# A change to a kernel

A Trainium2 kernel in raw Bass for eight cores. Each change is traced through the code before it is run; then its result is given, and at the end why.

## The inputs

From the reference program:

~~~python
kernel_name = 'mk_seq_preln_d1_jaxref_2048_50e964'
def setup_inputs(seed: int = 0):
    np.random.seed(seed)
    _w = jnp.asarray
    def _L0_attn_setup():
        import jax, jax.numpy as jnp
        import numpy as np
        EPS = 1e-06
        def rms_norm(x, weight):
            xf = x.astype(jnp.float32)
            normed = xf * jax.lax.rsqrt(jnp.mean(xf * xf, axis=-1, keepdims=True) + EPS)
            return normed.astype(x.dtype) * weight
        B, S, E = (2, 4096, 2048)
        H, D, M = (16, 128, 1024)
        key = jax.random.key(seed)
        ks = jax.random.split(key, 8)
        std = 0.02
        return {'query_input': jax.random.normal(ks[0], (B, S, E), dtype=jnp.float32), 'W_in': jax.random.normal(ks[1], (H * D, E), dtype=jnp.float32) * std, 'W_q': jax.random.normal(ks[2], (D, D), dtype=jnp.float32) * std, 'W_k': jax.random.normal(ks[3], (D, D), dtype=jnp.float32) * std, 'W_v': jax.random.normal(ks[4], (D, D), dtype=jnp.float32) * std, 'stored_patterns': jax.random.normal(ks[5], (H, M, D), dtype=jnp.float32) * std, 'norm_query_w': jnp.ones((E,), dtype=jnp.float32), 'norm_retrieved_w': jnp.ones((H * D,), dtype=jnp.float32), 'beta': jnp.asarray(1.0, dtype=jnp.float32)}
    _L0_attn_in = _L0_attn_setup()
    def _L0_ffn_setup():
        import jax, jax.numpy as jnp
        import numpy as np
        HIDDEN = 2048
        INTER = 8192
        B, S = (4, 1024)
        def _qmatmul(x, w_int8, scale):
            y = jnp.einsum('bsh,ho->bso', x, w_int8.astype(x.dtype))
            return y * scale
        key = jax.random.key(seed)
        ks = jax.random.split(key, 7)
        x = jax.random.normal(ks[0], (B, S, HIDDEN), dtype=jnp.float32)
        w_gate = jax.random.randint(ks[1], (HIDDEN, INTER), -128, 128, dtype=jnp.int32).astype(jnp.int8)
        w_up = jax.random.randint(ks[2], (HIDDEN, INTER), -128, 128, dtype=jnp.int32).astype(jnp.int8)
        w_down = jax.random.randint(ks[3], (INTER, HIDDEN), -128, 128, dtype=jnp.int32).astype(jnp.int8)
        s_gate = jax.random.uniform(ks[4], (INTER,), dtype=jnp.float32) * 0.02 + 0.001
        s_up = jax.random.uniform(ks[5], (INTER,), dtype=jnp.float32) * 0.02 + 0.001
        s_down = jax.random.uniform(ks[6], (HIDDEN,), dtype=jnp.float32) * 0.02 + 0.001
        return {'x': x, 'w_gate': w_gate, 'w_up': w_up, 'w_down': w_down, 's_gate': s_gate, 's_up': s_up, 's_down': s_down}
    _L0_ffn_in = _L0_ffn_setup()
    _d = {
        "L0_attn_query_input": _L0_attn_in["query_input"],
        "L0_attn_W_in": _L0_attn_in["W_in"],
        "L0_attn_W_q": _L0_attn_in["W_q"],
        "L0_attn_W_k": _L0_attn_in["W_k"],
        "L0_attn_W_v": _L0_attn_in["W_v"],
        "L0_attn_stored_patterns": _L0_attn_in["stored_patterns"],
        "L0_attn_norm_query_w": _L0_attn_in["norm_query_w"],
        "L0_attn_norm_retrieved_w": _L0_attn_in["norm_retrieved_w"],
        "L0_attn_beta": _L0_attn_in["beta"],
        "L0_ffn_w_gate": _L0_ffn_in["w_gate"],
        "L0_ffn_w_up": _L0_ffn_in["w_up"],
        "L0_ffn_w_down": _L0_ffn_in["w_down"],
        "L0_ffn_s_gate": _L0_ffn_in["s_gate"],
        "L0_ffn_s_up": _L0_ffn_in["s_up"],
        "L0_ffn_s_down": _L0_ffn_in["s_down"],
    }
    _x0 = _d["L0_attn_query_input"]
    _d["L0_attn_query_input"] = jax.random.normal(jax.random.fold_in(jax.random.key(seed), 1), (2, 4096, 2048), dtype=_x0.dtype)
    del _x0
    return _d
~~~

## The kernel

This version passes the check below. Parts that the changes do not touch are left out, as marked.

~~~python
import numpy as np
from contextlib import ExitStack
import concourse.bass as bass
import concourse.mybir as mybir
# ... lines 5 to 10 stand in the diff
AF = mybir.ActivationFunctionType
ALU = mybir.AluOpType
NCORE = 8
T = 1024
NT = 8
HT = 512
E = 2048
EC = 16
H = 16
D = 128
M = 1024
MC = 8
II = 8192
IC = 64
NQ = 4
# ... lines 26 to 28 left out
O_V = 32768
VW = 130
O_ET = 66048
O_PJ = 82432
# ... lines 33 to 47 stand in the diff
        self.n = 0
        self.ops = []
        self.seen = {}
    def wait(self, *toks):
        for tok in toks:
            if tok is None:
                continue
            sem, val = tok
            if self.seen.get(id(sem), 0) >= val:
                continue
            self.seen[id(sem)] = val
            self.ops.append(lambda En, s=sem, v=val: En.wait_ge(s, v))
    def do(self, fn, *toks):
        self.wait(*toks)
        self.ops.append(fn)
    def tick(self, fn, *toks):
        self.wait(*toks)
        self.n += 1
        self.ops.append(lambda En, fn=fn, s=self.sem: fn(En).then_inc(s, 1))
        return (self.sem, self.n)
class Slot:
    def __init__(self, sem):
        self.sem = sem
        self.n = 0
    def dma(self, lane, dst, src, *toks):
        lane.wait(*toks)
        self.n += 16
        lane.ops.append(lambda En, d=dst, s=src, h=self.sem: En.dma_start(out=d, in_=s).then_inc(h, 16))
        return (self.sem, self.n)
def _build_nc():
    nc = bass.Bass("TRN2", target_bir_lowering=False)
    def din(name, shape, dt):
        return nc.dram_tensor(name, shape, dt, kind="ExternalInput").ap()
# ... lines 81 to 85 left out
    wr_d = din("wr", [128, E], F32)
    sd_d = din("sd", [128, E], F32)
    wg_d = din("wg", [IC, 128, E], I8)
    wu_d = din("wu", [IC, 128, E], I8)
# ... lines 90 to 95 stand in the diff
            return ctx.enter_context(nc.sbuf_tensor(name, [128, cols], dt))
# ... lines 97 to 105 stand in the diff
        nqw = cols[:, 1:1 + EC]
        sgc = cols[:, 1 + EC:1 + EC + IC]
        suc = cols[:, 1 + EC + IC:1 + EC + 2 * IC]
        bsig = sb("bsig_s", 1, F32)
# ... lines 110 to 124 left out
        n2 = sb("n2_s", NT, F32)
        nwa = sb("nwa_s", 8, F32)
        nwb = sb("nwb_s", 8, F32)
        npa = sb("npa_s", 8, F32)
# ... lines 129 to 138 stand in the diff
        act = Lane(sem("act"))
        dve = Lane(sem("dve"))
        pool = Lane(sem("pool"))
        sp = Lane(sem("sp"))
        s_cols = Slot(sem("dcols"))
        s_mats = Slot(sem("dmats"))
        s_sc = Slot(sem("dsc"))
        s_x = [Slot(sem("dx%d" % i)) for i in range(4)]
        s_w = [Slot(sem("dw%d" % i)) for i in range(4)]
        s_pat = [Slot(sem("dp%d" % i)) for i in range(4)]
        s_wr = Slot(sem("dwr"))
# ... lines 150 to 155 stand in the diff
        def bank(b, n=512, at=0):
            return PS[:, b * 512 + at: b * 512 + at + n]
        t_flag = [None]
        def layer(safe):
            bank_free = [[] for _ in range(8)]
            xb = [fv(O_X, 2048), fv(O_X + 8192, 2048), fv(O_A + 16384, 2048), fv(O_A + 24576, 2048)]
            xg = [fv(O_X, 2048), fv(O_X + 8192, 2048), fv(O_PAT, 2048)]
            ns = [bv(O_NS, 2048), bv(O_NS + 4096, 2048)]
            wb = [bv(O_W + i * 4096, 2048) for i in range(4)]
            patb = [bv(O_PAT + i * 2048, 1024) for i in range(4)]
            kT = bv(O_KT, 16384)
            v3 = bv(O_V, H * MC * VW).rearrange("p (g c) -> p g c", c=VW)
            eT = [bv(O_ET + i * 8192, 4096) for i in range(2)]
            pj = [bv(O_PJ + i * 1024, 512) for i in range(2)]
# ... lines 170 to 176 stand in the diff
            t_x = [None] * NT
            t_cols = s_cols.dma(act, cols[:, 0:1 + EC], cols_d[:, 0:1 + EC])
            t_mats = s_mats.dma(pool, mats[:], mats_d)
            for j in range(4):
# ... lines 181 to 191 left out
            w_heads = []
# ... lines 193 to 202 left out
            w_done = {}
# ... lines 204 to 216 left out
                def op(f, e=eng):
                    def run():
                        tok[0] = e.tick(f, tok[0])
                    return run
# ... lines 221 to 239 left out
            def moments(xt, k, mv, i0, i1, *toks):
                st = bns[:, k * 24:(k + 1) * 24]
                dve.wait(*toks)
# ... lines 243 to 250 left out
            nsfree = [None, None]
# ... lines 252 to 266 left out
            def ln_more(j, n):
                i = slice(j, j + n)
                dve.do(lambda En: En.scalar_tensor_tensor(c13[:, i, 1], mv13[:, i, 0], -1.0, r13[:, i, 0],
                                                          ALU.mult, ALU.mult), (dve.sem, dve.n))
# ... lines 271 to 275 left out
            def ln_apply(j, t_nb, parts=1):
                r, c = r1[:, 2 * j:2 * j + 2], c1[:, 4 * j:4 * j + 4]
                w = E // parts
                for i in range(parts):
                    cs = slice(i * w, (i + 1) * w)
                    t_nqs[j] = pool.tick(lambda En, cs=cs: En.tensor_scalar(ns[j % 2][:, cs], xb[j % 4][:, cs], r[:, 1:2],
# ... lines 282 to 293 stand in the diff
                        t = pe.tick(f)
                return pb.rearrange("p (k t) -> p k t", t=128), t
            def nqT_part(j, k0, n, b, eng=dve, between=None):
                pb, t = transposed(b, ns[j % 2], k0, n, t_half.get((j, k0 * 128), t_nqs[j]), t_mats)
                if k0 + n == EC:
                    nsfree[j % 2] = t
                hf, o = j // 4, (j % 4) * 128
# ... lines 301 to 304 left out
                else:
                    act.wait(t)
                    for i in range(n):
                        if between is not None and i == n // 2:
                            between()
                        t = act.tick(lambda En, i=i: En.activation(nqT[hf][:, k0 + i, o:o + 128], pb[:, i, :], AF.Identity,
                                                                   scale=nqw[:, k0 + i:k0 + i + 1]))
                bank_free[b] = [t]
                t_nqT[hf][k0].append(t)
            def first_rows():
                t_s = [None] * 4
# ... lines 316 to 322 left out
                def roots(n):
                    return act.tick(lambda En: En.activation(r13[:, 0:n, 0], mv13[:, 0:n, 1], AF.Sqrt, bias=epc[:, 0:1]),
                                    (dve.sem, dve.n))
                def apply(j):
                    ln_apply(j, ln_shift(j, t_s[j]), 2)
                def turn(n):
                    pe.wait(t_mats)
# ... lines 330 to 343 left out
                t_g = pe.tick(lambda En: En.matmul(bank(7, 128), wk, wq, start=True, stop=True), t_mats)
# ... lines 345 to 375 left out
                proj_tiles(2, 3)
                proj_tiles(3, 4)
                kv(0, 2, dve, 7)
# ... lines 379 to 384 stand in the diff
                jobs = {(1, 0): [first_more], (14, 0): [lambda: ln_more(4, 4)], (11, 0): [load_wr]}
                def at(s, p, f):
                    jobs.setdefault((s, p), []).append(f)
# ... lines 388 to 405 left out
                late = [jobs[k] for k in sorted(jobs)]
                late = [f for fs in late for f in fs]
# ... lines 408 to 418 left out
            def kv(n, c, eng, b=7):
                h = e_heads[n]
                pat = patb[n % 4]
                pe.wait(t_pat[n], tg[0], *bank_free[b])
# ... lines 423 to 449 left out
            def proj(s, k0, k1):
                hf, h = slots[s]
                n = w_index[s]
                if k0 == 0:
                    pe.wait(t_w[n], *bank_free[6])
                w = wb[n % 4]
                for ec in range(k0, k1):
                    if ec % 8 == 0:
                        pe.wait(*t_nqT[hf][ec])
# ... lines 459 to 471 left out
            def proj_tiles(j0, j1):
                pe.wait(t_w[0])
                for ec in range(EC):
                    if ec % 8 == 0:
                        pe.wait(*t_nqT[0][ec][j0:j1])
# ... lines 477 to 483 left out
            def scores(s, p):
                hf, h = slots[s]
                b = 2 * (p % 2)
                pe.wait(t_pj[s], t_kT[h][p // 2], *bank_free[b], *bank_free[b + 1])
# ... lines 488 to 499 left out
            def scores_max(s, p):
# ... lines 501 to 503 left out
                pe.wait(t_pj[s], *t_kT[h], *bank_free[0], *bank_free[1])
# ... lines 505 to 508 left out
                t = dve.tick(lambda En: En.tensor_reduce(warm[:, 0:1], bank(0, 1024), mybir.AxisListType.X, ALU.max),
                             t, (act.sem, act.n))
                t = dve.tick(lambda En: En.tensor_scalar(warm[:, 1:2], warm[:, 0:1], -1.0, None, ALU.mult), t)
                t = act.tick(lambda En: En.activation(scratch, bank(0, 1024), AF.Exp, bias=warm[:, 1:2]),
                             t, (pe.sem, pe.n))
                bank_free[0] = [t]
                bank_free[1] = [t]
                pb, t = transposed(7, scratch, 0, 8, t)
# ... lines 517 to 519 left out
            t_A = [None, None]
            def values(s, j):
                hf, h = slots[s]
                b = 4 + j // 2
                o = (j % 2) * 132
                if j % 2 == 0:
                    pe.wait(*bank_free[b])
                pe.wait(t_exp[s], *t_v[h], t_ones)
# ... lines 528 to 535 left out
                if j % 2 == 1:
# ... lines 537 to 540 left out
                    t = dve.tick(lambda En: En.tensor_tensor(A3[:, j0:j0 + 2, h * 128:(h + 1) * 128], u3[:, :, 0:128],
                                                             r.unsqueeze(2).to_broadcast([128, 2, 128]), ALU.mult),
                                 t, *(t_nqs if hf else t_nqs[:4]))
                    bank_free[b] = [t]
# ... lines 545 to 550 stand in the diff
            def squares(j, c, h0, h1, *toks):
                a, b = h0 * 128, h1 * 128
                t = act.tick(lambda En: En.activation(ns[j % 2][:, 0:b - a], A3[:, j, a:b], AF.Square,
                                                      accum_out=ssq[:, 3 * j + c:3 * j + c + 1]), nsfree[j % 2], *toks)
                nsfree[j % 2] = t
# ... lines 556 to 568 stand in the diff
                plan = []
                tok = {}
                def at(pos, *fs):
                    plan.extend((pos, f) for f in fs)
                q, m = rq[:, j0:j0 + 4], ssm[:, j0:j0 + 4]
                s2 = ssq[:, 3 * j0:3 * j0 + 12].rearrange("p (j c) -> p j c", c=3)
                t_rq = [None]
                def mean():
                    cs = (0, 1, 2) if hf == 0 else (0, 1)
# ... lines 578 to 591 left out
                def weighted(j, c):
                    cs = slice(c * 256, (c + 1) * 256)
                    tok[("w", c % 2)] = pool.tick(lambda En: En.tensor_tensor(aw[c % 2], A3[:, j, cs], wr[:, cs], ALU.mult),
                                                  t_A[hf], t_wr[0], tok.get(("s", c % 2)))
                def summed_w(j, c):
                    x = xg[j % 3]
                    cs = slice(c * 256, (c + 1) * 256)
# ... lines 599 to 603 left out
                def summed(j, c):
                    x = xg[j % 3]
                    cs = slice(c * 512, (c + 1) * 512)
                    t = dve.tick(lambda En: En.scalar_tensor_tensor(
                        t3, A3[:, j, cs], rq[:, j:j + 1], wr[:, cs], ALU.mult, ALU.mult), t_rq[0], t_wr[0], tok.get("t3"))
                    tok["t3"] = dve.tick(lambda En: En.tensor_tensor(x[:, cs], x[:, cs], t3, ALU.add), t_x[j], t)
                    ended(j, c, tok["t3"])
                def ended(j, c, t):
                    tok[(j, c)] = t
                    if c == 3:
                        t_spill[j] = s_spill[j].dma(sp, x1sp_d[j], xg[j % 3], t)
                def stats(j, c):
                    x, st, mv = xg[j % 3], bns[:, (j % 2) * 24:(j % 2) * 24 + 24], mv2[:, 2 * j:2 * j + 2]
                    u = u1[:, 2 * j:2 * j + 1]
                    t = dve.tick(lambda En: En.bn_stats(st[:, c * 6:(c + 1) * 6], x[:, c * 512:(c + 1) * 512]), tok[(j, c)])
# ... lines 619 to 621 left out
                def root(j, n):
# ... lines 623 to 626 left out
                    def shift():
                        t = dve.tick(lambda En: En.scalar_tensor_tensor(n2[:, j:j + n], mv, -1.0, r2[:, j:j + n],
                                                                        ALU.mult, ALU.mult), tok[j][0])
                        for i in range(n):
# ... lines 631 to 637 stand in the diff
                        load_x(j + 3, t_spill[j], t_x1n[j])
                def x1T_of(j, pos):
                    for k, k0 in enumerate((0, 8)):
                        at(pos[k], lambda k0=k0: x1T_part(hf, j, k0, banks[(k0 // 8) % len(banks)]))
# ... lines 642 to 655 left out
                else:
                    for i, j in enumerate(js):
                        p0 = 6 + 6 * i
                        for c in range(4):
                            at(p0 + (0, 0, 2, 2)[c], lambda j=j, c=c: summed(j, c))
                            at(p0 + (3, 3, 4, 4)[c], lambda j=j, c=c: stats(j, c))
# ... lines 662 to 667 stand in the diff
                    hf, h = slots[s]
                    if s == 2:
                        run_all(late)
                    if s == H:
# ... lines 672 to 683 left out
                for hf, eng in ((0, pool), (1, dve)):
                    for _, f in rows_g(hf, [7], eng):
                        f()
            first_rows()
# ... lines 688 to 696 stand in the diff
                    hf, h = slots[s]
                    if s == H:
                        for j in range(3):
# ... lines 700 to 705 stand in the diff
                    for p in range(4):
                        scores(s, p)
                        if s + 1 < NS and p < 2:
# ... lines 709 to 713 left out
                        for f in jobs.get((s, p), ()):
                            f()
                        while side and side[0][0] <= 4 * (s - H - 1) + p:
# ... lines 717 to 787 stand in the diff
                pv_done[0] = (pe.sem, pe.n)
            okb = bv(O_ET + 8192, 128)
            cnt = bv(O_ET + 8448, 1)
            tf = [None]
            def check_rows():
# ... lines 793 to 795 left out
            def check_heads():
# ... lines 797 to 799 left out
                bank_free[7] = [tf[0]]
            def check_all():
                t = pe.tick(lambda En: En.matmul(PS[0:1, 7 * 512:7 * 512 + 1], cnt, v3[:, 0, D:D + 1],
                                                 start=True, stop=True), tf[0], *bank_free[7])
# ... lines 804 to 843 stand in the diff
            pairs = [(q, j) for q in range(NQ) for j in jorder]
            def load_xr(k):
# ... lines 846 to 852 stand in the diff
            def residual(k):
                if k < len(pairs) and k not in t_res:
                    j = pairs[k][1]
                    t_res[k] = act.tick(lambda En: En.activation(xr[k % 8], xr[k % 8], AF.Identity,
                                                                 bias=c1[:, 4 * j + 1:4 * j + 2],
                                                                 scale=c1[:, 4 * j + 2:4 * j + 3]), t_xr[k])
                return t_res.get(k)
            def epilogue(k, t, a, b, out):
                q, j = pairs[k]
                o = ob[k % 8][:, a:b]
                cs = slice(q * 512 + a, q * 512 + b)
# ... lines 864 to 867 left out
                ep[k] = t
                t = out.dma(sp, out_d[j][:, cs], o, t)
                residual(k + 1)
                load_xr(k + 8)
# ... lines 872 to 884 stand in the diff
                        for c in range(4):
                            if j == jorder[-1] and c == 3:
                                wd_done[q * 16 + g] = pe.tick(down(q, g, j, c))
# ... lines 888 to 894 stand in the diff
                            if g == 15 and c == 3:
                                t = pe.tick(down(q, g, j, c))
                            else:
                                pe.do(down(q, g, j, c))
# ... lines 899 to 902 left out
                wd_done[q * 16 + 14] = t
                wd_done[q * 16 + 15] = t
                load_wd(q * 16 + 22)
# ... lines 906 to 912 stand in the diff
            e.wait(t_flag[0])
        fast = [e.ops for e in lanes]
        for e in lanes:
            e.ops = []
            e.wait(*ends)
        outs_slow = layer(True)
        slow = [e.ops for e in lanes]
        def program(i):
            def run(En):
                for f in fast[i]:
                    f(En)
                bad = En.value_load(flag[0:1, 0:1])
                if i == 4:
                    for h, v in outs_fast:
                        En.wait_ge(h, v)
                with En.If(bad != 0):
                    for f in slow[i]:
                        f(En)
                    if i == 4:
                        for h, v in outs_slow:
                            En.wait_ge(h, v)
# ... lines 934 to 953 left out
    B, S, E_ = x.shape
    xt = x.reshape(B * S, E_)
    winT = np.ascontiguousarray(f32(L0_attn_W_in).reshape(H, 128, EC, 128).transpose(0, 3, 2, 1)).reshape(H, 128, E)
    mats = np.ascontiguousarray(np.concatenate(
        [f32(L0_attn_W_k), f32(L0_attn_W_q), f32(L0_attn_W_v).T, np.eye(128, dtype=np.float32)], axis=1))
# ... lines 959 to 967 left out
    wg = np.ascontiguousarray(wg8.reshape(EC, 128, IC, 128).transpose(2, 1, 0, 3)).reshape(IC, 128, E)
    wu = np.ascontiguousarray(wu8.reshape(EC, 128, IC, 128).transpose(2, 1, 0, 3)).reshape(IC, 128, E)
# ... lines 970 to 974 left out
        in_maps.append(dict(shared, x=xs))
    return in_maps, (B, S, E_)
def kernel(**inputs):
    in_maps, (B, S, E_) = _prepare(**inputs)
# ... lines 979 to 982 left out
~~~

## The check

Each version is built for the chip and then run in the instruction-level simulator with its race detector on. The run must end, and the outputs must be finite and agree with the reference within bounds. A version can fail by a data race, a semaphore race, a deadlock, NaN or inf, wrong values, a read of memory that it has not written, or a refusal by the build. The simulator fills memory that was never written with NaN and refuses most reads of bytes that still belong to an earlier tile.

## Change 1, to the kernel above

~~~diff
--- before.py
+++ after.py
@@ -5,6 +5,7 @@
 from concourse.bass_utils import run_bass_kernel_spmd
 F32 = mybir.dt.float32
 BF16 = mybir.dt.bfloat16
+F16 = mybir.dt.float16
 I8 = mybir.dt.int8
 I32 = mybir.dt.int32
 U8 = mybir.dt.uint8
@@ -33,15 +34,19 @@
 O_A = 84480
 O_NS = 117248
 O_PAT = 125440
-O_FUSE = 0
-O_SG = 131072
+O_F = 0
+O_RX = 57344
+O_ST = 65536
+O_S = 76288
 O_NQT = 133632
 O_X = 166400
 O_T3 = 182784
 O_WR = 184832
 O_W = 193024
 ARENA = 209408
-N_HALF = 14
+NP = IC // 2
+NE = 14
+NG = 7
 class Lane:
     def __init__(self, sem):
         self.sem = sem
@@ -90,6 +95,7 @@
     wd_d = din("wd", [NQ, 16, 128, E], I8)
     out_d = nc.dram_tensor("out", [NT, 128, E], F32, kind="ExternalOutput").ap()
     x1sp_d = nc.dram_tensor("x1sp", [NT, 128, E], F32, kind="ExternalOutput").ap()
+    fsp_d = nc.dram_tensor("fsp", [2 * NE, 128, T], BF16, kind="ExternalOutput").ap()
     ctx = ExitStack()
     with ctx:
         def sb(name, cols, dt):
@@ -97,9 +103,11 @@
         AR = sb("arena", ARENA, U8)
         ARb = AR.bitcast(BF16)
         ARf = AR.bitcast(F32)
+        ARh = AR.bitcast(F16)
         mats = sb("mats_s", 512, BF16)
         wk, wq, wvT, ident = [mats[:, i * 128:(i + 1) * 128] for i in range(4)]
         gm = wk
+        ident16 = mats.bitcast(F16)[:, 128:256]
         flag = sb("flag_s", 1, I32)
         cols = sb("cols_s", 1 + EC + 2 * IC, F32)
         beta = cols[:, 0:1]
@@ -129,10 +137,13 @@
         npb = sb("npb_s", 8, F32)
         def bv(off, n):
             return ARb[:, off // 2: off // 2 + n]
+        def hv(off, n):
+            return ARh[:, off // 2: off // 2 + n]
         def fv(off, n):
             return ARf[:, off // 4: off // 4 + n]
         PS = ctx.enter_context(nc.psum_tensor("PS", [128, 4096], F32))
         PSb = PS.bitcast(BF16)
+        PSh = PS.bitcast(F16)
         def sem(name):
             return ctx.enter_context(nc.semaphore(name))
         pe = Lane(sem("pe"))
@@ -150,6 +161,9 @@
         s_spill = [Slot(sem("dsp%d" % i)) for i in range(NT)]
         s_wd = [Slot(sem("dwd%d" % i)) for i in range(8)]
         s_sd = Slot(sem("dsd"))
+        s_raw = [Slot(sem("dr%d" % i)) for i in range(10)]
+        s_st = [Slot(sem("dst%d" % i)) for i in range(8)]
+        s_rl = [Slot(sem("drl%d" % i)) for i in range(NG)]
         s_xg = [Slot(sem("dxg%d" % i)) for i in range(3)]
         s_xr = [Slot(sem("dxr%d" % i)) for i in range(8)]
         s_out = [Slot(sem("dout%d" % i)) for i in range(9)]
@@ -170,7 +184,8 @@
             A = bv(O_A, NT * E)
             A3 = A.rearrange("p (j c) -> p j c", c=E)
             nqT = [bv(O_NQT + hf * 16384, 8192).rearrange("p (ec t) -> p ec t", t=HT) for hf in range(2)]
-            x1T = nqT
+            ns16 = [hv(O_NS, 2048), hv(O_NS + 4096, 2048)]
+            x1T = [hv(O_NQT + hf * 16384, 8192).rearrange("p (ec t) -> p ec t", t=HT) for hf in range(2)]
             t3 = fv(O_T3, 512)
             aw = [fv(O_T3, 256), fv(O_T3 + 1024, 256)]
             wr = fv(O_WR, 2048)
@@ -282,12 +297,12 @@
                                                                             c[:, 0:1], ALU.mult, ALU.add),
                                          t_nb, t_x[j], nsfree[j % 2])
                     t_half[(j, i * w)] = t_nqs[j]
-            def transposed(b, src, k0, n, *toks):
-                pb = PSb[:, b * 1024: b * 1024 + n * 128]
+            def transposed(b, src, k0, n, *toks, ps=PSb, one=ident):
+                pb = ps[:, b * 1024: b * 1024 + n * 128]
                 pe.wait(*bank_free[b], *toks)
                 for i in range(n):
                     f = lambda En, i=i: En.transpose(pb[:, i * 128:(i + 1) * 128],
-                                                     src[:, (k0 + i) * 128:(k0 + i + 1) * 128], ident)
+                                                     src[:, (k0 + i) * 128:(k0 + i + 1) * 128], one)
                     if i < n - 1:
                         pe.do(f)
                     else:
@@ -379,6 +394,7 @@
                 kv(0, 3, act, 4)
             t_r0 = [None]
             def first_more():
+                t_id16[0] = dve.tick(lambda En: En.tensor_copy(ident16, ident), t_mats)
                 t = dve.tick(lambda En: En.reciprocal(r13[:, 0:4, 0], r13[:, 0:4, 0]), t_r0[0])
                 ln_more(0, 4)
             def second_rows():
@@ -545,6 +561,7 @@
                     t_A[hf] = t
             t_spill = [None] * NT
             t_x1T = [[], []]
+            t_id16 = [None]
             t_x1n = [None] * NT
             def load_x(j, *toks):
                 t_x[j] = s_xg[j % 3].dma(sp, xg[j % 3], x_d[j], *toks)
@@ -556,13 +573,69 @@
                 t_ssq[(j, c)] = t
             t_ssq = {}
             def x1T_part(hf, j, k0, b):
-                pb, t = transposed(b, ns[j % 2], k0, 8, t_x1n[j])
+                pb, t = transposed(b, ns16[j % 2], k0, 8, t_x1n[j], t_id16[0], ps=PSh, one=ident16)
                 if k0 == 8:
                     nsfree[j % 2] = t
                 o = (j % 4) * 128
-                t = dve.tick(lambda En: En.tensor_copy(x1T[hf][:, k0:k0 + 8, o:o + 128], pb), t)
+                dst = x1T[hf][:, k0:k0 + 8, o:o + 128]
+                if hf == 0:
+                    t = dve.tick(lambda En: En.tensor_copy(dst, pb), t)
+                else:
+                    t = act.tick(lambda En: En.activation(dst, pb, AF.Copy), t)
                 bank_free[b] = [t]
                 t_x1T[hf].append(t)
+            rawb = [hv(O_W + i * 4096, 2048) for i in range(4)]
+            rawb += [hv(O_A + 16384 + i * 4096, 2048) for i in range(4)]
+            rawb += [hv(O_RX + i * 4096, 2048) for i in range(2)]
+            x00, x01 = x1T[0][:, 0:8], x1T[0][:, 8:16]
+            x10, x11 = x1T[1][:, 0:8], x1T[1][:, 8:16]
+            s1, s2, s4 = [hv(O_S + i * 8192, 4096).rearrange("p (ec t) -> p ec t", t=HT) for i in range(3)]
+            w1 = [hv(O_PAT + m * 2048, 1024) for m in range(2)]
+            w2 = [hv(O_PAT + 4096 + m * 2048, 1024) for m in range(2)]
+            w4 = [hv(O_NS + m * 2048, 1024) for m in range(2)]
+            t_raw = {}
+            raw_free = [[] for _ in range(10)]
+            t_sum = [None]
+            t_ws = {}
+            p_done = {}
+            t_rows = [None]
+            def raw_of(n, m, i):
+                return 4 * ((n + 1) % 2) + 2 * m + i
+            def block(n, m, i, half):
+                return rawb[raw_of(n, m, i)][:, half * 1024:(half + 1) * 1024]
+            def load_raw(n, m, i, *toks):
+                k = raw_of(n, m, i)
+                t_raw[(n, m, i)] = s_raw[k].dma(pool, rawb[k], (wg_d, wu_d)[m][2 * n + i], *raw_free[k], *toks)
+            def sum_tile(j):
+                cs = slice((j % 4) * 128, (j % 4) * 128 + 128)
+                a00, a01, a10, a11, b1, b2, b4 = [v[:, :, cs] for v in (x00, x01, x10, x11, s1, s2, s4)]
+                def op(dst, x, y, alu):
+                    def run():
+                        t_sum[0] = dve.tick(lambda En: En.tensor_tensor(dst, x, y, alu), t_sum[0], *t_x1T[0], *t_x1T[1])
+                    return run
+                return [op(b1, a10, a11, ALU.add), op(b2, b1, a00, ALU.subtract),
+                        op(a10, a00, a10, ALU.subtract), op(b4, a01, b2, ALU.subtract)]
+            def sum1(n, m):
+                t_ws[(1, n, m)] = dve.tick(lambda En: En.tensor_tensor(w1[m], block(n, m, 1, 0), block(n, m, 0, 0),
+                                                                       ALU.subtract),
+                                           t_raw[(n, m, 0)], t_raw[(n, m, 1)], p_done.get((5, n - 1, m)))
+            def sum2(n, m):
+                t_ws[(2, n, m)] = dve.tick(lambda En: En.tensor_tensor(w2[m], block(n, m, 1, 1), w1[m], ALU.subtract),
+                                           t_ws[(1, n, m)], p_done.get((6, n - 1, m)))
+            def sum3(n, m):
+                b = block(n, m, 1, 0)
+                t_ws[(3, n, m)] = pool.tick(lambda En: En.tensor_tensor(b, block(n, m, 1, 1), b, ALU.subtract),
+                                            t_raw[(n, m, 1)], t_ws[(1, n, m)])
+            def sum4(n, m, *toks):
+                t_ws[(4, n, m)] = pool.tick(lambda En: En.tensor_tensor(w4[m], block(n, m, 0, 1), w2[m], ALU.subtract),
+                                            t_raw[(n, m, 0)], t_ws[(2, n, m)], p_done.get((4, n - 1, m)), *toks)
+            def sums_first():
+                dve.wait(t_spill[5], t_x1n[5])
+                for m in range(2):
+                    sum1(0, m)
+                    sum2(0, m)
+                for m in range(2):
+                    sum3(0, m)
             def rows_g(hf, banks, eng):
                 j0 = hf * 4
                 js = [j0 + i for i in range(4)]
@@ -631,7 +704,7 @@
                             tok[j + i] = [t]
                     return shift
                 def x1n(j):
-                    t_x1n[j] = act.tick(lambda En: En.activation(ns[j % 2], xg[j % 3], AF.Identity,
+                    t_x1n[j] = act.tick(lambda En: En.activation(ns16[j % 2], xg[j % 3], AF.Identity,
                                                                  bias=n2[:, j:j + 1], scale=r2[:, j:j + 1]),
                                         tok[j][0], nsfree[j % 2])
                     if j + 3 < NT:
@@ -662,6 +735,10 @@
                         at(p0 + 5, lambda j=j: root(j, 1)())
                         at(p0 + 8, lambda j=j: x1n(j))
                         x1T_of(j, (p0 + 10, p0 + 12))
+                        if j == NT - 1:
+                            at(p0 + 12, sums_first if not safe else (lambda: None))
+                        for f in sum_tile(j):
+                            at(p0 + 12, f)
                 return sorted(plan, key=lambda e: e[0])
             def slow_attention(late, sums):
                 for s in range(NS):
@@ -688,9 +765,11 @@
             def load_late(j):
                 t_x[j] = s_x[j % 4].dma(sp, xb[j % 4], x_d[j], t_nqs[j - 4], t_w[max(t_w)])
             jobs, late, sums = second_rows()
+            v_end = [None]
             if safe:
                 slow_attention(late, sums)
                 side = []
+                v_end[0] = t_A[1]
             else:
                 side = []
                 for s in range(NS):
@@ -700,6 +779,8 @@
                             load_x(j, t_nqs[NT - 1], pat_done[H - 1])
                     if s == H + 1:
                         side = rows_g(0, [7], pool)
+                    if s == H + 10:
+                        v_end[0] = t_A[1]
                     nxt = None
                     if s + 1 < NS and slots[s + 1][0] == 0:
                         nxt = e_heads.index(slots[s + 1][1])
@@ -717,71 +798,18 @@
                             side.pop(0)[1]()
                 assert not side
                 side = rows_g(1, [6, 7], dve)
-            fuse = bv(O_FUSE, IC * T).rearrange("p (ic t) -> p ic t", t=T)
-            items = [(ic, (0,)) for ic in range(N_HALF)] + [(ic, (1,)) for ic in range(N_HALF)]
-            items += [(ic, (0, 1)) for ic in range(N_HALF, IC)]
-            NI = len(items)
-            t_wg = {}
-            up_done = {}
-            t_fuse = [None] * IC
-            sgs = [bv(O_ET, 1024), bv(O_ET + 2048, 1024), bv(O_T3, 1024), bv(O_SG, 1024)]
-            sg_free = [None] * 4
-            def load_gu(i):
-                if i >= NI:
-                    return
-                ic = items[i][0]
-                a, b = (2 * i) % 4, (2 * i) % 4 + 1
-                if i < 2:
-                    n0 = len(w_heads)
-                    f0 = [w_done[n] for n in range(n0 - 4, n0)]
-                else:
-                    f0 = [up_done[i - 2]]
-                t_wg[i] = (s_w[a].dma(pool, wb[a], wg_d[ic], *f0), s_w[b].dma(pool, wb[b], wu_d[ic], *f0))
-            load_gu(0)
-            load_gu(1)
-            def item(i, late=None):
-                ic, hfs = items[i]
-                nh = len(hfs)
-                if nh == 1:
-                    bg = 2 * (i % 2)
-                    bu = bg + 1
-                else:
-                    bg = 4 * (i % 2)
-                    bu = bg + 2
-                wg, wu = wb[(2 * i) % 4], wb[(2 * i) % 4 + 1]
-                for k, (b0, w) in enumerate(((bg, wg), (bu, wu))):
-                    pe.wait(t_wg[i][k])
-                    for n, hf in enumerate(hfs):
-                        pe.wait(*bank_free[b0 + n], *t_x1T[hf])
-                        for hc in range(EC):
-                            f = lambda En, n=n, hf=hf, hc=hc, b0=b0, w=w: En.matmul(
-                                bank(b0 + n), w[:, hc * 128:(hc + 1) * 128], x1T[hf][:, hc, :],
-                                start=(hc == 0), stop=(hc == EC - 1))
-                            if n == nh - 1 and hc == EC - 1:
-                                t = pe.tick(f)
-                            else:
-                                pe.do(f)
-                    if k == 0:
-                        t_g = t
-                        if late is not None:
-                            late()
-                    else:
-                        t_u = t
-                up_done[i] = t_u
-                load_gu(i + 2)
-                z = (i % 2) if i < 2 * N_HALF + 4 else 2 + i % 2
-                sg = sgs[z][:, 0:512 * nh]
-                t_s = act.tick(lambda En: En.activation(sg, bank(bg, 512 * nh), AF.Silu, scale=sgc[:, ic:ic + 1]),
-                               t_g, t_wr[1], sg_free[z], pv_done[0])
-                c0 = hfs[0] * 512
-                t = dve.tick(lambda En: En.scalar_tensor_tensor(fuse[:, ic, c0:c0 + 512 * nh], bank(bu, 512 * nh),
-                                                                suc[:, ic:ic + 1], sg, ALU.mult, ALU.mult), t_u, t_s, t_wr[1])
-                sg_free[z] = t
-                for n in range(nh):
-                    bank_free[bg + n] = [t_s]
-                    bank_free[bu + n] = [t]
-                t_fuse[ic] = t
+            sg_e = [bv(O_ST + 4096 + i * 1024, HT) for i in range(4)]
+            stage = [bv(O_ST + i * 1024, HT) for i in range(8)]
+            p1c = [[fv((2 * n + m) * 2048, HT) for m in range(2)] for n in range(NE)]
+            t_p1 = {}
+            t_it = {}
+            t_st = [None] * 8
+            n_st = [0]
+            t_st_all = []
+            t_fin = [[] for _ in range(NP)]
             pv_done = [None]
+            def put_by(ic, half, k, t):
+                t_st[k] = s_st[k].dma(sp, fsp_d[ic][:, half * HT:(half + 1) * HT], stage[k], t)
             def tail_values():
                 for j in range(4):
                     values(NS - 1, j)
@@ -804,40 +832,216 @@
                 t_flag[0] = dve.tick(lambda En: En.tensor_scalar(flag[0:1, :], PS[0:1, 7 * 512:7 * 512 + 1],
                                                                  float(NT * H * 128), None, ALU.not_equal), t)
                 bank_free[7] = [t_flag[0]]
-            checks = {N_HALF + 1: check_rows, N_HALF + 2: check_heads, N_HALF + 3: check_all}
-            for i in range(NI):
-                if i == 0 and not safe:
-                    item(0, tail_values)
-                else:
-                    if i == N_HALF:
-                        assert not side
-                        t_gend = (dve.sem, dve.n)
-                        act.wait(t_gend, t_spill[5], t_x1n[5])
-                    item(i)
-                    while side and side[0][0] <= 3 * i:
-                        side.pop(0)[1]()
-                    if not safe and i in checks:
-                        checks[i]()
+            checks = {2: check_rows, 3: check_heads, 4: check_all}
+            ring = [(0, 1), (2, 3), (8, 9)]
+            w_last = {n % 4: w_done[n] for n in w_done}
+            def load_item(k):
+                if k < NE:
+                    i = ring[(k + 1) % 3]
+                    if k < 3:
+                        f0 = [v_end[0]] if i[0] == 8 else [w_last[b] for b in i]
+                    else:
+                        f0 = [t_it[k - 3]]
+                    t_it[("w", k)] = [s_raw[b].dma(pool, rawb[b], w[2 * k], *f0) for b, w in zip(i, (wg_d, wu_d))]
+            def product(b, w, x, first, last):
+                for hc in range(8):
+                    f = lambda En, hc=hc: En.matmul(bank(b), w[:, hc * 128:(hc + 1) * 128], x[:, hc, :],
+                                                    start=(first and hc == 0), stop=(last and hc == 7), skip_group_check=not first)
+                    if hc < 7:
+                        pe.do(f)
+                    else:
+                        return pe.tick(f)
+            def item1(k, late=None):
+                for m in range(2):
+                    b = 2 * (k % 3) + m
+                    pe.wait(t_it[("w", k)][m], *bank_free[b], *t_x1T[0])
+                    t = product(b, rawb[ring[(k + 1) % 3][m]][:, 0:1024], x00, True, True)
+                    if m == 0 and late is not None:
+                        late()
+                    t_p1[(k, m)] = act.tick(lambda En, b=b, m=m: En.activation(p1c[k][m], bank(b), AF.Copy), t, pv_done[0])
+            def item2(k):
+                g, u = 2 * (k % 3), 2 * (k % 3) + 1
+                ts = []
+                for m in range(2):
+                    b = 2 * (k % 3) + m
+                    pe.wait(t_p1[(k, m)])
+                    ts.append(product(b, rawb[ring[(k + 1) % 3][m]][:, 1024:2048], x01, False, True))
+                t_it[k] = ts[1]
+                z = k % 4
+                sg = sg_e[z]
+                t_s = act.tick(lambda En: En.activation(sg, bank(g), AF.Silu, scale=sgc[:, 2 * k:2 * k + 1]),
+                               ts[0], t_wr[1], t_it.get(("s", k - 4)))
+                t = dve.tick(lambda En: En.scalar_tensor_tensor(stage[z], bank(u), suc[:, 2 * k:2 * k + 1], sg,
+                                                                ALU.mult, ALU.mult), ts[1], t_s, t_wr[1], t_st[z])
+                t_it[("s", k)] = t
+                bank_free[g] = [t_s]
+                bank_free[u] = [t]
+                put_by(2 * k, 0, z, t)
+            for k in range(3):
+                load_item(k)
+            item1(0, None if safe else tail_values)
+            for k in range(NE):
+                if k + 1 < NE:
+                    item1(k + 1)
+                item2(k)
+                while side and side[0][0] <= 3 * k:
+                    side.pop(0)[1]()
+                load_item(k + 3)
+                if k == NE - 4:
+                    for m in range(2):
+                        for i in range(2):
+                            load_raw(0, m, i, t_rows[0])
+                if not safe and k in checks:
+                    checks[k]()
+            assert not side
+            if safe:
+                sums_first()
+            for i in range(2):
+                raw_free[i] = [t_it[NE - 3]]
+                raw_free[2 + i] = [t_it[NE - 2]]
+            for m, i in ((0, 0), (0, 1), (1, 0), (1, 1)):
+                load_raw(1, m, i)
+            t_gend = (dve.sem, dve.n)
+            xw = [[fv(O_X + m * 6144 + i * 2048, HT) for i in range(3)] for m in range(2)]
+            sgw = [bv(O_X + 12288 + i * 1024, HT) for i in range(4)]
+            x_free = {}
+            sg_free = [None] * 4
+            x_done = t_x1n[5:] + t_spill[5:]
+            act.wait(*x_done)
+            dve.wait(*x_done)
             sdt = fv(O_WR, 2048)
-            wdb = [bv(O_X + i * 4096, 2048) for i in range(3)] + [bv(O_NQT + i * 4096, 2048) for i in range(5)]
-            xr = [fv(O_W + i * 2048, 512) for i in range(8)]
-            ob = [fv(O_X + 12288, 512), fv(O_X + 14336, 512)] + [fv(O_NQT + 20480 + i * 2048, 512) for i in range(6)]
-            h_end = up_done[NI - 1]
-            g_end = t_x1n[5:] + t_spill[5:]
             t_sd = s_sd.dma(sp, sdt, sd_d, t_gend)
-            NG = NQ * 16
+            wdb = [bv(O_A + 16384 + i * 4096, 2048) for i in range(4)] + [bv(O_W + i * 4096, 2048) for i in range(4)]
+            gorder = list(range(NG, 16)) + list(range(NG))
             t_wd = {}
             wd_done = {}
             def load_wd(g):
-                if g < NG and g not in t_wd:
-                    toks = [wd_done.get(g - 8)]
-                    if g < 8:
-                        toks += g_end if g < 3 else [h_end]
-                    t_wd[g] = s_wd[g % 8].dma(pool, wdb[g % 8], wd_d[g // 16, g % 16], *toks)
-            for g in range(8):
+                if g < NQ * 16 and g not in t_wd:
+                    toks = [wd_done[g - 8]] if g >= 8 else [(pe.sem, pe.n)]
+                    t_wd[g] = s_wd[g % 8].dma(pool, wdb[g % 8], wd_d[g // 16, gorder[g % 16]], *toks)
+            def pair(n):
+                early = n < NE
+                if early:
+                    order = ((6, 0), (5, 0), (6, 1), (5, 1), (7, 0), (3, 0), (7, 1), (3, 1), (4, 0), (4, 1))
+                    ahead = {(6, 1): [(sum1, 0)], (5, 1): [(sum1, 1)], (7, 0): [(sum2, 0)], (3, 0): [(sum2, 1)]}
+                else:
+                    order = ((1, 0), (1, 1), (5, 0), (5, 1), (6, 0), (6, 1), (2, 0), (7, 0), (2, 1), (7, 1),
+                             (3, 0), (4, 0), (3, 1), (4, 1))
+                    ahead = {(5, 1): [(sum1, 0), (sum1, 1)], (6, 1): [(sum2, 0), (sum2, 1)]}
+                for m in range(2):
+                    sum4(n, m, *([nsfree[0], nsfree[1]] if n == 0 else []))
+                sgt = [None] * 4
+                def add(b, m, i, other, *toks):
+                    dst = xw[m][i]
+                    t = dve.tick(lambda En: En.tensor_tensor(dst, bank(b), other, ALU.add), x_free.get((m, i)), *toks)
+                    bank_free[b] = [t]
+                    x_free[(m, i)] = t
+                    return t
+                def copy(b, m, i, tok):
+                    t = act.tick(lambda En: En.activation(xw[m][i], bank(b), AF.Copy), tok, x_free.get((m, i)))
+                    bank_free[b] = [t]
+                    x_free[(m, i)] = t
+                def ended(m, i, half, z, src, tok):
+                    ic = 2 * n + i
+                    if m == 0:
+                        sgt[z] = act.tick(lambda En: En.activation(sgw[z], src, AF.Silu, scale=sgc[:, ic:ic + 1]),
+                                          tok, sg_free[z])
+                        return sgt[z]
+                    if early:
+                        k = n_st[0] % 8
+                        n_st[0] += 1
+                        dst, toks = stage[k], [t_st[k]]
+                    else:
+                        o = (ic - 2 * NE) * 2048 + half * 1024
+                        dst, toks = bv(o, HT), t_st_all if o >= O_ST else []
+                    t = dve.tick(lambda En: En.scalar_tensor_tensor(dst, src, suc[:, ic:ic + 1], sgw[z],
+                                                                    ALU.mult, ALU.mult), tok, sgt[z], *toks)
+                    sg_free[z] = t
+                    if early:
+                        put_by(ic, half, k, t)
+                    else:
+                        t_fin[n].append(t)
+                    return t
+                for p, m in order:
+                    b = {1: 2 * (n % 2) + m, 2: 4 + m, 3: 6 + m, 5: 6 + m}.get(p, 2 * (n % 2) + m)
+                    pe.wait(*bank_free[b])
+                    if p < 4:
+                        pe.wait(t_raw[(n, m, 0 if p < 3 else 1)])
+                        w = block(n, m, 0, p - 1) if p < 3 else block(n, m, 1, 1)
+                    else:
+                        pe.wait(t_ws[({4: 4, 5: 1, 6: 2, 7: 3}[p], n, m)])
+                        w = {4: w4[m], 5: w1[m], 6: w2[m], 7: block(n, m, 1, 0)}[p]
+                    if p in (3, 5, 6, 7):
+                        pe.wait(t_sum[0])
+                    pe.wait(*t_x1T[0], *t_x1T[1])
+                    first = p in (1, 2, 5) or (p == 6 and early)
+                    t = product(b, w, {1: x00, 2: x01, 3: s4, 4: x11, 5: s1, 6: s2, 7: x10}[p], first, True)
+                    p_done[(p, n, m)] = t
+                    if early:
+                        one, t1 = p1c[n][m], t_p1[(n, m)]
+                        if p == 6:
+                            add(b, m, 2, one, t, t1)
+                        elif p == 5:
+                            add(b, m, 1, one, t, t1)
+                        elif p == 7:
+                            t = add(b, m, 1, xw[m][1], t)
+                            x_free[(m, 1)] = ended(m, 1, 1, 1, xw[m][1], t)
+                        elif p == 3:
+                            t = add(b, m, 2, xw[m][2], t)
+                            x_free[(m, 2)] = ended(m, 1, 0, 2, xw[m][2], t)
+                        else:
+                            t = add(b, m, 0, one, t, t1)
+                            x_free[(m, 0)] = ended(m, 0, 1, 3, xw[m][0], t)
+                    else:
+                        if p in (1, 5, 6):
+                            copy(b, m, (0, 1, 2)[(1, 5, 6).index(p)], t)
+                        elif p == 2:
+                            t = add(b, m, 0, xw[m][0], t)
+                            x_free[(m, 0)] = ended(m, 0, 0, 0, xw[m][0], t)
+                        elif p == 7:
+                            t = add(b, m, 1, xw[m][1], t)
+                            x_free[(m, 1)] = ended(m, 1, 1, 1, xw[m][1], t)
+                        elif p == 3:
+                            t = add(b, m, 2, xw[m][2], t)
+                            x_free[(m, 2)] = ended(m, 1, 0, 2, xw[m][2], t)
+                        else:
+                            bank_free[b] = [ended(m, 0, 1, 3, bank(b), t)]
+                    if n + 1 < NP:
+                        for f, mm in ahead.get((p, m), ()):
+                            f(n + 1, mm)
+                if n + 1 < NP:
+                    for m in range(2):
+                        sum3(n + 1, m)
+                for m in range(2):
+                    for i in range(2):
+                        raw_free[raw_of(n, m, i)] = [p_done.get((2, n, m)), t_ws[(4, n, m)]] if i == 0 else \
+                            [p_done[(3, n, m)], p_done[(7, n, m)]]
+                if n + 2 < NP:
+                    for i in range(2):
+                        for m in range(2):
+                            load_raw(n + 2, m, i)
+                if n == NE - 1:
+                    t_st_all.extend(t_st)
+            for n in range(NP):
+                pair(n)
+                if n == NP - 2:
+                    for g in range(4):
+                        load_wd(g)
+            sdt = fv(O_WR, 2048)
+            xr = [fv(O_X + i * 2048, 512) for i in range(8)]
+            ob = [fv(O_NS + i * 2048, 512) for i in range(8)]
+            h_end = (pe.sem, pe.n)
+            g_end = [(act.sem, act.n), (dve.sem, dve.n)]
+            for g in range(4, 8):
                 load_wd(g)
-            fb = [bg for bg in range(8)]
-            jorder = fb[4:] + fb[:4] if (NI - 1) % 2 == 0 else fb[:4] + fb[4:]
+            def early_at(ic):
+                return O_NQT + ic * 2048 if ic < 16 else O_S + (ic - 16) * 2048
+            t_rl = []
+            for g in range(NG):
+                dst = bv(early_at(4 * g), 4096).rearrange("p (i t) -> p i t", t=T)
+                t_rl.append(s_rl[g].dma(sp, dst, fsp_d[4 * g:4 * g + 4].rearrange("i p t -> p i t"), h_end, *t_st_all))
+            fuse = [bv(early_at(ic), T) if ic < 2 * NE else bv(O_F + (ic - 2 * NE) * 2048, T) for ic in range(IC)]
+            jorder = [0, 1, 4, 5, 6, 7, 2, 3]
             t_xr = {}
             ep = {}
             t_out = {}
@@ -846,7 +1050,7 @@
                 if k < len(pairs):
                     q, j = pairs[k]
                     t_xr[k] = s_xr[k % 8].dma(act, xr[k % 8], x1sp_d[j][:, q * 512:(q + 1) * 512],
-                                              t_spill[j], ep.get(k - 8), h_end)
+                                              t_spill[j], ep.get(k - 8), h_end, *g_end)
             for k in range(8):
                 load_xr(k)
             t_res = {}
@@ -872,13 +1076,16 @@
                 return t
             ends_out = []
             def down(q, g, j, c):
-                ic = g * 4 + c
-                return lambda En: En.matmul(bank(j), fuse[:, ic, j * 128:(j + 1) * 128],
+                ic = gorder[g] * 4 + c
+                return lambda En: En.matmul(bank(j), fuse[ic][:, j * 128:(j + 1) * 128],
                                             wdb[(q * 16 + g) % 8][:, c * 512:(c + 1) * 512],
-                                            start=(ic == 0), stop=(ic == IC - 1))
+                                            start=(g == 0 and c == 0), stop=(g == 15 and c == 3))
+            def ready(g):
+                k = gorder[g]
+                return [t_rl[k]] if k < NG else t_fin[2 * k] + t_fin[2 * k + 1]
             for q in range(NQ):
                 for g in range(14):
-                    pe.wait(t_wd[q * 16 + g], *[t_fuse[g * 4 + c] for c in range(4)])
+                    pe.wait(t_wd[q * 16 + g], *ready(g))
                     for j in jorder:
                         if g == 0:
                             pe.wait(*bank_free[j])
@@ -888,7 +1095,7 @@
                             else:
                                 pe.do(down(q, g, j, c))
                     load_wd(q * 16 + g + 8)
-                pe.wait(t_wd[q * 16 + 14], t_wd[q * 16 + 15], *t_fuse[56:])
+                pe.wait(t_wd[q * 16 + 14], t_wd[q * 16 + 15], *ready(14), *ready(15))
                 for k, j in enumerate(jorder):
                     for g in (14, 15):
                         for c in range(4):
@@ -906,7 +1113,7 @@
                 load_wd(q * 16 + 23)
             return ends_out[-9:]
         outs_fast = layer(False)
-        slots_all = [s_cols, s_sc, s_mats, s_wr, s_sd] + s_x + s_w + s_pat + s_spill + s_wd + s_xg + s_xr + s_out
+        slots_all = [s_cols, s_sc, s_mats, s_wr, s_sd] + s_x + s_w + s_pat + s_spill + s_wd + s_xg + s_xr + s_out + s_raw + s_st + s_rl
         ends = [(e.sem, e.n) for e in (pe, act, dve, pool, sp) if e.n] + [(e.sem, e.n) for e in slots_all]
         lanes = (pe, act, dve, pool, sp)
         for e in lanes:
~~~

### Trace

1. Hunks in order.
   - F16 is added.
   - Constants: O_RX=57344, O_ST=65536, O_S=76288, NE=14, NG=7.
   - DRAM `fsp` and the fp16 views of the arena, `mats` and PSUM are added.
   - Semaphores `s_raw`, `s_st` and `s_rl` are added.
   - `x1T` and `ns16` become fp16; `transposed` takes `ps` and `one`.
   - `first_more` writes `ident16` over the old `wq`.
   - Raw weight slots, the sums s1/s2/s4 and w1/w2/w4, and `load_raw` are added.
   - `rows_g` gains `sum_tile` and `sums_first`; `v_end` is added.
   - The gate/up phase becomes `item1`/`item2` plus `pair`.
   - The down phase reads reloaded rows in `gorder`.

2. Arena map.
   - p1c: 28*2048 = 57344 bytes, ending at O_RX. rawb[8..9] run to 65536, and the eight stages to 73728.
   - `okb` is at 74240 and `cnt` at 74496, both below O_S=76288. The s buffers take 24576 bytes, to 100864, which is O_A+16384.
   - rawb[4..7] take 100864 to 117248, exactly rows 4..7 of A. Row 7 of A is rawb[7].
   - No growth beyond ARENA.

3. Is the seven-product algebra right? W_ik is weight block (i, k half).
   - Late pair: bank 2*(n%2)+m holds P1, then P1+P6, then P1+P6+P7.
   - P1+P6+P7 = W11x11 - W10x11 + W00x10 + W00x11. Adding P5 = (W10-W00)(x10+x11) gives W10x10 + W11x11, correct.
   - Bank 6+m holds P5+P3. With P1+P6 it gives W10x00 + W11x01, correct.
   - P4 added to the first bank gives W00x10 + W01x11, correct.
   - Early pairs take P1 from p1c: `add(b, m, 2, one, ...)` and `add(b, m, 1, one, ...)`. They give the same sums.
   - int8 sums stay within 512, exact in fp16. Values close.

4. PSUM. The Trainium skill's PSUM page says a matmul without first_mm adds where its bits are set. P6/P7/P4 and P3 restart nothing in their bank, and each waits `*bank_free[b]` after the copy or add. item1/item2 use banks 0..5, side work 6 and 7, `tail_values` 4 and 5; item1(2) waits for `bank_free`. item2 waits `t_p1` before adding to the bank just read. Closed.

5. fp16 transposes: input, identity and PSUM view are all fp16, with even runs. `ident16` overwrites wq after `t_mats` only. The G matmul reads wq on PE. `kv(0, 2, dve, 7)` waits `tg[0]` on PE and is emitted before the DVE write, so DVE evacuations probably order it; those lines are left out.

6. Fusion space in late pairs: ic 28 at byte 0, ic 63 ending at 73728. Writes at o >= O_ST wait `t_st_all`, filled after pair 13. p1c was last read by DVE, and the first late write waits for its own add's DVE tick, later than those reads. The reload to O_NQT and O_S waits `h_end`. wdb 0..3 reuse rawb 4..7 after pair(30), with `(pe.sem, pe.n)`; pair 30 uses slots 4..7 and pair 31 slots 0..3. Closed.

7. w1/w2 over xg[2]: `dve.wait(t_spill[5], t_x1n[5])`, and j=5 is its last tenant. w4 over ns waits `nsfree`. xw over xg waits `x_done`. s buffers over A rows 0..3 and eT[1]: `sum_tile` waits `*t_x1T[0], *t_x1T[1]`, behind the first half and the tail values. Closed.

8. Ring slots: load_item(0) takes (2,3), (1) takes (8,9), (2) takes (0,1). The last users are k=12 of (2,3) and k=11 of (0,1), matching `raw_free`. The first load of 8 and 9 overwrites V of heads 11 to 15, behind `v_end`, taken at s==H+10. Whether those heads are finished depends on `slots`, which is left out. Open.

9. First loads of rawb[4..7], over A rows 4..7: `if k == NE - 4:` (k=10) calls `load_raw(0, m, i, t_rows[0])`. Who sets `t_rows[0]`? The diff has `t_rows = [None]` and this read, with no assignment. The name is new here, so unchanged lines have no evident reason to fill it. `Lane.wait` skips None, and `raw_free[4..7]` are empty lists. The DMAs carry no wait of their own.

10. Who reads A row 7 last? `summed(7, c)` on DVE. For i=3, p0=24, so c=0,1 are at 24 and c=2,3 at 26. Side work is popped at `side[0][0] <= 3 * k`: position 24 at k=8, position 26 at k=9. Both are emitted before k=10, but on DVE, while the DMA is on the pool queue.

11. Does an earlier pool wait cover them? At k=10 `load_item(13)` waits `t_it[10]`, the PE tick of item2(10). What did PE wait for before it?
    - item1(11) uses banks 4 and 5 and waits `bank_free` from item2(8). That DVE tick precedes the k=8 side work.
    - item2(10) waits `t_p1[(10, m)]` on ACT. That copy follows the k=8 side on ACT; root(6) at 23 is on DVE and depends on stats(6) at 21 and 22, still before position 24.
    - x1T parts of j=5 are at 22 and 24 and depend on x1n(5). Parts of j=6 are at 28 and 30, after item2(10) on PE.
    - item2(9)'s DVE result gates only bank 1, next used by item1(12), which comes later.
    So nothing carries completion of `summed(7, 0..3)` to the pool queue.

12. Correction check: rows_g(1) runs with eng=dve and its loads go on sp, so the printed lines give pool no other wait. The DVE reads of A3[:,7,...] and the DMA write of rawb[7] are unordered. In time, DVE would often finish while PE runs item1(11) and item2(10), so values may survive; a detector going by semaphores would still report the pair. The Trainium skill's overview says engines run in parallel and synchronise only through semaphores.

13. Other places: `sums_first` at position 36 pops at k=12, after the k=10 loads, so `t_raw` exists, and `assert not side` holds since 36 <= 39. DVE read-after-write in `add`/`ended` carries tokens.

14. Weighing: algebra, banks and the later overlays hold. The fault found is the never-filled `t_rows[0]`, which leaves the DMA into A row 7 unordered with its last DVE readers, on every schedule in the happens-before sense. `v_end` is a second possible race of the same kind. Doubt remains only over hidden lines and how the detector judges order. The forecast is a data race.

Verdict before the run: it fails with a data race (chance of passing: 36 in 100).

### Result

The version failed with a data race.

~~~text
RaceCondition: Single-core race (core 0)
WRITE(arena) without proper synchronization with prior op READ(arena) which is DVE instruction #452, but this WRITE is only synchronized with DVE instructions through #432. The current op is SDMA packets on SWDGE queue 0 (qPoolDynamic) engines 0,1,2,3,4,5,6,7,8,9,10,11,12,13,14,15 (#79 on engine 0).
Prior Instruction I-22384 : DVE TensorScalarPtr out=[dt.float32@arena_set+45696:[[52352, 128], [1, 512]]] in=[dt.bfloat16@arena_set+56576:[[104704, 128], [1, 512]], dt.float32@rq_s_set+7:[[8, 128], [1, 1]], dt.float32@arena_set+46208:[[52352, 128], [1, 512]]] op0=AluOpType.mult reverse0=False op1=AluOpType.mult reverse1=False apply_transpose=False is_tensor_scalar_addr=False is_scalar_tensor_tensor=True is_tensor_tensor_scan=False negate_second_output=False  update:S[dve]++1
Current Instruction I-28534 :  PL DMACopy out=[dt.float16@arena_set+56576:[[104704, 128], [1, 2048]]] in=[dt.int8@wu_set+262144:[[2048, 128], [1, 2048]]] queue=qPoolDynamic mode=Copy oob_is_err=True cce_op=AluOpType.bypass single_packet=False ant_dge_precooked=False  update:S[dr7]+=16
~~~

## Trying a fix

Steps 9 to 11 found it: DVE #452 is `summed(7, 0)` reading A row 7, the write is `load_raw(0, 1, 1)` on `dr7`, and `t_rows[0]` stays None. The same slip: `sum2(n + 1, m)` rewrites `w2[m]` without waiting for `sum4(n, m)` on pool.

~~~diff
--- before.py
+++ after.py
@@ -622,5 +622,5 @@
             def sum2(n, m):
                 t_ws[(2, n, m)] = dve.tick(lambda En: En.tensor_tensor(w2[m], block(n, m, 1, 1), w1[m], ALU.subtract),
-                                           t_ws[(1, n, m)], p_done.get((6, n - 1, m)))
+                                           t_ws[(1, n, m)], p_done.get((6, n - 1, m)), t_ws.get((4, n - 1, m)))
             def sum3(n, m):
                 b = block(n, m, 1, 0)
@@ -686,4 +686,6 @@
                     if c == 3:
                         t_spill[j] = s_spill[j].dma(sp, x1sp_d[j], xg[j % 3], t)
+                        if j == NT - 1:
+                            t_rows[0] = t
                 def stats(j, c):
                     x, st, mv = xg[j % 3], bns[:, (j % 2) * 24:(j % 2) * 24 + 24], mv2[:, 2 * j:2 * j + 2]
~~~

The token of `summed(7, 3)` is set at k=9, before the loads at k=10, and DVE order puts every read of rows 4 to 7 behind it. The added wait in `sum2` names a pool tick already emitted, so neither wait should close a cycle. No space or bank changes. The phases after k=10 have not yet been shown to run clean, so a later race in `pair` or the down phase is the remaining risk. Chance of passing: 80 in 100.

The patched version passed the check.

The run confirms that both added waits build and end, and that no race is reported with them; the patched version was not run on a chip. It cures the fault. The `sum2` wait was not tested alone, so its need rests on the code. It is not quite "the same slip": `t_rows[0]` was named and never filled, while `sum2` never named the token of `sum4`. What the first wait gives up is that the loads over rows 4 to 6 also wait for row 7. "every read" holds for DVE; ACT's `squares` is likely covered through `rq`.

## Why change 1 failed

The rule comes from the Trainium skill's overview: engines synchronise only through semaphores. Before the change these bytes of `A` were next written as `fuse` by DVE, whose wait on `t_s` came behind ACT's wait on `t_gend`. A chip could be harmed, since the cast weights could land before a late DVE read; that was not tried on a chip. For `w2`, a buffer's rewrite must be ordered behind its readers on every engine, and `p_done` of P6 covers PE's read but not that of `sum4` on pool.

The trace in hindsight. The forecast was right, by the real cause. Step 9 decided it, and steps 10 and 11 hold.

Step 4 is false in "P6/P7/P4 and P3 restart nothing in their bank". In early pairs `first = p in (1, 2, 5) or (p == 6 and early)` makes P6 start its bank, which the values need.

Step 7 closed `w2` on its first write and missed its reuse against pool's `sum4`. No run reported that race; the patched version adds the wait.

Step 8's open `v_end` doubt rested on the left-out `slots`, and step 5's "probably" on left-out lines. The patched version keeps both places and passed, so the checker finds no race there.

To carry over. When a change introduces a token holder and a wait helper that skips `None`, find the assignment that runs before each read of it. For a scratch buffer rewritten every iteration, list every engine that reads it, not only the matmul.
